# A change to a kernel

A Trainium2 kernel in raw Bass. Each change is traced through the code before it is run; then its result is given, and at the end why.

## The inputs

From the reference program:

~~~python
kernel_name = 'mk_xattn_ffn_d1_seqx_r8_72e220'
~~~

The reference program's inputs, by name, type and shape:

~~~text
x: float32 [64, 64, 128]
ctx_1024: float32 [64, 64, 128]
mask_BxS2_ff1: float32 [64, 64]
L0_xattn_wq: float32 [128, 128]
L0_xattn_wk: float32 [128, 128]
L0_xattn_wv: float32 [128, 128]
L0_xattn_ln_gamma: float32 [128]
L0_xattn_ln_beta: float32 [128]
L0_xattn_dense_w: float32 [128, 128]
L0_xattn_dense_b: float32 [128]
L0_ffn_ln1_g: float32 [128]
L0_ffn_ln1_b: float32 [128]
L0_ffn_ln2_g: float32 [128]
L0_ffn_ln2_b: float32 [128]
L0_ffn_Wq: float32 [128, 128]
L0_ffn_bq: float32 [128]
L0_ffn_Wk: float32 [128, 128]
L0_ffn_bk: float32 [128]
L0_ffn_Wv: float32 [128, 128]
L0_ffn_bv: float32 [128]
L0_ffn_Wp: float32 [128, 128]
L0_ffn_bp: float32 [128]
L0_ffn_gate_W: float32 [128, 8]
L0_ffn_gate_b: float32 [8]
L0_ffn_exp_W1: float32 [8, 128, 512]
L0_ffn_exp_b1: float32 [8, 512]
L0_ffn_exp_W2: float32 [8, 512, 128]
L0_ffn_exp_b2: float32 [8, 128]
~~~

## The kernel

This version passes the check below. Parts that the changes do not touch are left out, as marked.

~~~python
from contextlib import ExitStack
import concourse.bass as bass
from concourse import mybir
ALU = mybir.AluOpType
ACT = mybir.ActivationFunctionType
AX = mybir.AxisListType
F32 = mybir.dt.float32
F32R = mybir.dt.float32r
BF16 = mybir.dt.bfloat16
U32 = mybir.dt.uint32
I32 = mybir.dt.int32
P = 128
# ... lines 13 to 17 left out
def xattn_attention_moe(nc: bass.Bass, a, out):
    B, S, D = a["x"].shape
    HEADS = 16
    HD = D // HEADS
    TILES = B * S // P
    T = 4
    N = T * P
    GROUPS = TILES // T
    E, _, H = a["L0_ffn_exp_W1"].shape
# ... lines 27 to 32 stand in the diff
    ROW = D + 2
    BLOCKS = (2 * TOKENS + E * (P - 1)) // P
    REGION = TOKENS + P
    SPARE = E * REGION
    RING = 8
    PAIRS = 2 * TOKENS
    assert D == P and BPT == 2 and HG * S == 512
    x_v = a["x"].rearrange("(g t b) s d -> g (b s) t d", t=T, b=BPT)
    ctx_v = a["ctx_1024"].rearrange("(g t b) s d -> g (b s) t d", t=T, b=BPT)
    w2_v = a["L0_ffn_exp_W2"].rearrange("e (c p) d -> e p c d", p=P)
    b1_v = a["L0_ffn_exp_b1"].rearrange("e (c p) -> p e c", p=P)
    em_v = a["mask_BxS2_ff1"].rearrange("(g t b) s -> g (b s) t", t=T, b=BPT)
    out_v = out.rearrange("(g t b) s d -> g (b s) t d", t=T, b=BPT)
    with ExitStack() as ctx:
        def sb(name, shape, dt=F32):
            return ctx.enter_context(nc.sbuf_tensor(name, shape, dt))
        def lanes(name, shape, dt=F32):
            return [sb(f"{name}{u}", shape, dt) for u in LANES]
        def sems(names):
            return [ctx.enter_context(nc.semaphore(n)) for n in names.split()]
        bank = [ctx.enter_context(nc.psum_tensor(f"bank{k}", [P, 512], F32)) for k in range(8)]
        score_bank, probT_bank, pv_bank, front_bank, end_bank = bank[0:2], bank[2], bank[3], bank[4:7], bank[7]
        ident = sb("ident", [P, P])
        ident_bf = sb("ident_bf", [P, P], BF16)
# ... lines 57 to 63 stand in the diff
        ones_col = sb("ones_col", [P, 1])
        ones_r = sb("ones_r", [1, P], F32R)
        iota8 = sb("iota8", [P, E])
        region = sb("region", [P, E])
        before = sb("before", [P, P], BF16)
# ... lines 69 to 89 left out
        cols = sb("cols", [P, 8])
# ... lines 91 to 113 left out
        rsv = sb("rsv", [P, T])
        vb = sb("vb", [P, T, D])
        ss = sb("ss", [P, 3 * T])
# ... lines 117 to 125 stand in the diff
        pT = sb("pT", [P, 4, P])
        rden = sb("rden", [P, HEADS])
        yT = w_raw[:, :, :].rearrange("p w d -> p (w d)")
# ... lines 129 to 165 left out
        rows = [sb(f"rows{i}", [P, ROW]) for i in range(RING)]
        hT = lanes("hT", [P, P])
        mid = lanes("mid", [P, CH, P])
        plain = lanes("plain", [P, D])
        back = [sb(f"back{i}", [P, D]) for i in range(4)]
        first = [places[:, i // 2, 2 * (i % 2) + j, :, :] for i in range(GROUPS) for j in range(2)]
        (w_loaded, cT_ps, em2_ok, emb_ok, xpb_ok, xn_ok, kf_ok, out_ok,
         stored, xT_ok, lg_ok, cT_ok, xT_ps, k_ps, qbd_ok, q_ps, vbd_ok, v_ps, qn_ok, qT_ps, kp_ok, vn_ok,
         ks_ps, vp_ok, qr_ok, kv_ps, kvz_ok, qp_ok, au_ps, att_ok, aT_ps, aT_ok, o_ps, h_ok, hT_ps, hT_ok,
# ... lines 175 to 193 stand in the diff
        scattered = sems("scattered0 scattered1")
        w1_loaded = sems("w1_loaded0 w1_loaded1 w1_loaded2 w1_loaded3")
        row_loaded = sems(" ".join(f"row_loaded{i}" for i in range(RING)))
        returned = sems(" ".join(f"returned{i}" for i in range(RING)))
        y_loaded = sems(" ".join(f"y_loaded{i}" for i in range(GROUPS)))
# ... lines 199 to 202 left out
        def t4(ap):
            return ap.rearrange("p (t d) -> p t d", t=T)
        def over_d(ap):
# ... lines 206 to 211 stand in the diff
        weights = [
            (w_raw[:, 0, :], a["L0_xattn_wq"]), (w_raw[:, 1, :], a["L0_xattn_wk"]),
            (w_raw[:, 2, :], a["L0_xattn_wv"]), (w_raw[:, 3, :], a["L0_xattn_dense_w"]),
            (db_raw[:, :], row(a["L0_xattn_dense_b"])),
            (gamma_b[:, :], row(a["L0_xattn_ln_gamma"]).broadcast_to([P, D])),
            (beta_b[:, :], row(a["L0_xattn_ln_beta"]).broadcast_to([P, D])),
            (cols[:, GX], col(a["L0_xattn_ln_gamma"])), (cols[:, BX], col(a["L0_xattn_ln_beta"])),
# ... lines 219 to 257 left out
        with nc.Block() as block:
            @block.sync
            def _(sp):
# ... lines 261 to 269 left out
                sp.dma_start(spare_v, blank[:, :].unsqueeze(1).broadcast_to([P, GROUPS, ROW])).then_inc(moe_loaded, 16)
                for e in range(E):
                    sp.dma_start(w2[:, e, :, :], w2_v[e]).then_inc(moe_loaded, 16)
                    sp.dma_start(b1[:, e, :], b1_v[:, e, :], allow_slow_non_contiguous=True).then_inc(moe_loaded, 16)
# ... lines 274 to 285 left out
                sp.wait_ge(tails_ok, 1)
                for e in range(E):
                    tail = sp.value_load(tail_of[0:1, e:e + 1], min_val=e * REGION, max_val=e * REGION + TOKENS)
                    sp.dma_start(sorted_dram[bass.ds(tail, P), :], blank[:, :]).then_inc(blanked, 16)
                for u in LANES:
                    sp.wait_ge(scattered[u], GROUPS // 2 * 2 * T * 16)
                sp.wait_ge(blanked, E * 16)
                sp.wait_ge(table_ok, 1)
                sp.wait_ge(moe_loaded, (2 * E + 2) * 16)
                def load_block(i, s, expert, place_of):
                    if i >= RING:
                        sp.wait_ge(returned[s], i // RING * 16)
                    sp.dma_start(rows[s][:, :], sorted_dram[bass.ds(place_of, P), :]).then_inc(row_loaded[s], 16)
# ... lines 299 to 317 left out
            def _(pe):
                F0, F1, F2 = front_bank
# ... lines 320 to 327 left out
                def context_T(k, u):
# ... lines 329 to 333 left out
                    transposes(end_bank, c_sb[u]).then_inc(cT_ps, 1)
                def x_T(k):
                    pe.wait_ge(xn_ok, k + 1)
                    pe.wait_ge(cT_ok, k + 1)
                    transposes(end_bank, xn).then_inc(xT_ps, 1)
                def project_k(k):
                    pe.wait_ge(cT_ok, k + 1)
                    if not (isinstance(k, int) and k == 0):
                        pe.wait_ge(kf_ok, k)
                    per_tile(F1, cT, wx[:, 1, :]).then_inc(k_ps, 1)
# ... lines 344 to 350 stand in the diff
                        pe.wait_ge(vbd_ok, k)
                    per_tile(F0, cT, wx[:, 2, :]).then_inc(v_ps, 1)
                def q_T(k):
                    pe.wait_ge(qn_ok, k + 1)
                    transposes(F2, qn).then_inc(qT_ps, 1)
# ... lines 356 to 376 left out
                def linear_attention(k, part):
                    if part == 0:
# ... lines 379 to 382 left out
                        last.then_inc(den_ps, 1)
# ... lines 384 to 386 left out
                def attention_T(k):
                    for part in range(2):
                        pe.wait_ge(att_ok, 2 * k + 1 + part)
# ... lines 390 to 394 left out
                    pe.matmul(t4(F1[:, :]), ones_r[:, :], over_t(db_lo[:, :]), start=False, stop=True,
                              skip_group_check=True)
                def dense(k):
                    pe.wait_ge(aT_ok, 2 * k + 2)
                    for t in range(T):
                        last = pe.matmul(t4(F1[:, :])[:, t, :], xnT[:, t * P:t * P + P], wx[:, 3, :],
                                         start=False, stop=True, skip_group_check=True)
# ... lines 402 to 405 left out
                def project_self(k):
                    pe.wait_ge(hT_ok, k + 1)
                    h = h1T[:, :, :].rearrange("p t n -> p (t n)")
# ... lines 409 to 427 stand in the diff
                              mx[:, n % 2, :].unsqueeze(2).broadcast_to([P, HG, S]),
                              start=False, stop=True, skip_group_check=True).then_inc(sm_ps, 1)
                def probs_T(k, n):
                    pe.wait_ge(p_ok, k * UNITS + (n + 1))
                    for j in range(4):
                        last = pe.transpose(probT_bank[:, j * P:j * P + P], pr[:, n % 2, j * P:j * P + P], ident[:, :])
                    last.then_inc(pT_ps, 1)
                def probs_values(k, u, n):
                    t = n // 2
                    pe.wait_ge(pT_ok, k * UNITS + (n + 1))
                    if n == 0:
                        pe.wait_ge(vbd_ok, k + 1)
                    if n % 2 == 0 and not (isinstance(k, int) and k * T + t == 0):
# ... lines 441 to 447 left out
                def y_T(k, u):
                    pe.wait_ge(y_ok, (k + 1) * T)
                    opened = k + 3
                    pe.wait_ge(xT_ok, min(opened, GROUPS) if isinstance(k, int) else opened)
                    if not (isinstance(k, int) and k == 0):
                        pe.wait_ge(lg_ok, k)
                    transposes(end_bank, y[u]).then_inc(yT_ps, 1)
                def project_out(k):
                    pe.wait_ge(yT_ok, k + 1)
                    per_tile(end_bank, yT, wf[:, 3, :]).then_inc(f_ps, 1)
                def a_T(k, u):
                    pe.wait_ge(a_ok, k + 1)
                    transposes(end_bank, send[u][:, :, 0, 0:D]).then_inc(aT2_ps, 1)
                def gate_logits(k):
# ... lines 462 to 464 left out
                    for t in range(T):
                        last = pe.matmul(lg[:, t, :], hgT[:, t, :], gate_w[:, :], start=False, stop=True,
                                         skip_group_check=True)
                    last.then_inc(lg_ps, 1)
                def ranks(k):
# ... lines 470 to 475 left out
                    for n in range(1, T):
                        pe.matmul(rk[:, n:T, :], ones_bf[:, :], picked[:, 0:T - n, :], start=False, stop=True,
                                  skip_group_check=True)
                    pe.matmul(rk, ones_bf[:, :], over_t(seen_bf[:, :]), start=False, stop=True,
                              skip_group_check=True).then_inc(rank_ps, 1)
# ... lines 481 to 494 left out
                    h_T(k)
                    project_self(k)
# ... lines 497 to 508 stand in the diff
                        probs_values(k, u, n - 1)
                    if prev:
                        if n == 0:
                            y_T(*prev)
                        if n == 1:
                            project_out(prev[0])
# ... lines 515 to 523 stand in the diff
                            linear_attention(nxt[0], 0)
                        if n == 5:
# ... lines 526 to 532 stand in the diff
                        if n == 3:
                            key_sums(nxt[0])
                            key_values(nxt[0])
# ... lines 536 to 548 left out
                def finish(k, u):
# ... lines 550 to 555 left out
                    pe.wait_ge(seen_ok, k + 2)
                    pe.matmul(pv_bank[0:1, 320:320 + E], ones_bf[:, 0:1], seen_bf[:, :], start=True, stop=True)\
                      .then_inc(count_ps, 1)
                pe.wait_ge(consts, 1)
                pe.wait_ge(w_ready, 1)
                schedule(pe, opening, front, slot, finish)
                turned, hidden, result = bank[0:2], (bank[2], bank[4], bank[5], bank[6]), (bank[3], bank[7])
                def rows_T(i, s):
                    pe.wait_ge(row_loaded[s], (i // RING + 1) * 16)
                    if i >= 2:
                        pe.wait_ge(rT_ok, i - 1)
                    pe.transpose(turned[s % 2][:, 0:P], rows[s][:, 0:D], ident[:, :]).then_inc(rT_ps, 1)
                def middle(i, s):
                    pe.wait_ge(rT_ok, i + 1)
                    pe.wait_ge(w1_loaded[s % 4], (i // 4 + 1) * 16)
                    if i >= 2:
                        pe.wait_ge(mid_ok, CH * (i - 1))
                    for c in range(CH):
                        last = pe.matmul(hidden[2 * (s % 2) + c // 2][:, c % 2 * P:c % 2 * P + P],
                                         w1[s % 4][:, c * P:c * P + P], hT[s % 2][:, :], start=True, stop=True)
                        if c % 2:
                            last.then_inc(mid_ps, 1)
                def output(i, s, expert):
                    if i >= 2:
                        pe.wait_ge(y2_ok, i - 1)
# ... lines 581 to 592 left out
                pe.wait_ge(table_ok, 1)
                pe.wait_ge(moe_loaded, (2 * E + 2) * 16)
# ... lines 595 to 601 left out
            def _(act):
                A = nc.scalar.activation
                F0, F1, F2 = front_bank
                def copy_cT(k):
# ... lines 606 to 608 left out
                    nc.scalar.copy(cT[:, :], end_bank[:, :]).then_inc(cT_ok, 1)
                def copy_xT(k):
# ... lines 611 to 613 left out
                    nc.scalar.copy(xnT[:, :], end_bank[:, :]).then_inc(xT_ok, 1)
                def squares(k):
                    for w, src, ready in ((1, F1, k_ps), (0, F2, q_ps), (2, F0, v_ps)):
                        act.wait_ge(ready, k + 1)
                        A(sq[:, w, :], src[:, :], ACT.Square).then_inc(sq_ok, 1)
                def q_relu(k):
                    act.wait_ge(qT_ps, k + 1)
                    A(qp[:, :], F2[:, :], ACT.Relu, bias=cols[:, BX], scale=cols[:, GX]).then_inc(qr_ok, 1)
                def copy_aT(k):
                    for part in range(2):
                        act.wait_ge(aT_ps, 2 * k + 1 + part)
                        nc.scalar.copy(
                            xnT[:, part * 256:part * 256 + 256].rearrange("p (b h n) -> p n b h", b=4, n=4),
                            (F2, F0)[part][:, :].rearrange("p (n b x h) -> p n b x h", n=4, b=4, x=2)[:, :, :, 0, :])\
                            .then_inc(aT_ok, 1)
                def square_o(k):
                    act.wait_ge(o_ps, k + 1)
                    A(sq[:, 0, :], F1[:, :], ACT.Square).then_inc(o2_ok, 1)
                def copy_hT(k):
                    act.wait_ge(hT_ps, k + 1)
# ... lines 634 to 645 stand in the diff
                def copy_pT(k, n):
                    act.wait_ge(pT_ps, k * UNITS + (n + 1))
                    if not (isinstance(k, int) and k * UNITS + n == 0):
                        act.wait_ge(pv_ps, k * UNITS + n)
                    nc.scalar.copy(pT[:, :, :], probT_bank[:, :].rearrange("p (j q) -> p j q", j=4)).then_inc(pT_ok, 1)
                def copy_yT(k):
                    act.wait_ge(yT_ps, k + 1)
                    nc.scalar.copy(yT[:, :], end_bank[:, :]).then_inc(yT_ok, 1)
                def copy_h2T(k):
                    act.wait_ge(aT2_ps, k + 1)
                    A(hgT[:, :, :], t4(end_bank[:, :]), ACT.Identity, bias=cols[:, B2], scale=cols[:, G2])\
# ... lines 657 to 660 left out
                def exp_gap(k):
                    act.wait_ge(dl_ok, k + 1)
                    A(dlt[:, :], dlt[:, :], ACT.Exp).then_inc(e_ok, 1)
# ... lines 664 to 710 left out
                hidden = (bank[2], bank[4], bank[5], bank[6])
                def gelu(i, s, expert):
                    if i >= 2:
                        act.wait_ge(y2_ps, i - 1)
                    for c in range(CH):
                        if c % 2 == 0:
                            act.wait_ge(mid_ps, 2 * i + c // 2 + 1)
                        A(mid[s][:, c, :], hidden[2 * s + c // 2][:, c % 2 * P:c % 2 * P + P], ACT.Gelu,
                          bias=b1[:, bass.ds(expert, 1), c]).then_inc(mid_ok, 1)
                act.wait_ge(table_ok, 1)
                act.wait_ge(moe_loaded, (2 * E + 2) * 16)
# ... lines 722 to 725 left out
            def _(pool):
                G = nc.gpsimd
                steps = [0]
                def step(ins):
                    steps[0] += 1
                    ins.then_inc(setup, 1)
                    pool.wait_ge(setup, steps[0])
                def keep(ap, fill, compare, base, pattern, channel):
                    step(G.affine_select(out=ap, in_=ap, compare_op=compare, fill=fill, base=base,
                                         pattern=pattern, channel_multiplier=channel))
# ... lines 736 to 753 left out
                step(G.iota(block_i[:, :], pattern=[[1, BLOCKS]], base=0, channel_multiplier=0,
                            allow_small_or_imprecise_dtypes=True))
                step(G.memset(ones_bf[:, :], 1.0))
                step(G.memset(before[:, :], 1.0))
                keep(before[:, :], 0.0, ALU.is_gt, 0, [[1, P]], -1)
                step(G.memset(upto[:, :, :], 1.0))
                keep(upto[:, :, :], 0.0, ALU.is_ge, 0, [[1, E], [-1, E]], 0)
# ... lines 761 to 774 stand in the diff
                    return G.tensor_tensor(dst, src, minus_half[:, 0:n], ALU.pow)
                def x_scale(k):
                    pool.wait_ge(x_var, k + 1)
                    inv_sqrt(x_rs[:, :], x_ve[:, :], T).then_inc(x_rstd, 1)
                def x_and_mask(k, u):
                    pool.wait_ge(m_loaded[u], (k // 2 + 1) * 16)
                    G.tensor_tensor(em2[:, :], em[u][:, :], em[u][:, :], ALU.mult).then_inc(em2_ok, 1)
# ... lines 782 to 786 left out
                    G.tensor_tensor(xpb[:, :, :], x_sb[u][:, :, :], over_t(beta_b[:, :]), ALU.add).then_inc(xpb_ok, 1)
# ... lines 788 to 791 left out
                def values(k):
                    pool.wait_ge(vn_ok, k + 1)
                    G.tensor_tensor(vp[:, :, :], vp[:, :, :], over_t(gamma_b[:, :]), ALU.mult).then_inc(value_step, 1)
                    pool.wait_ge(value_step, k + 1)
                    G.tensor_tensor(vp[:, :, :], vp[:, :, :], vb[:, :, :], ALU.add).then_inc(vp_ok, 1)
# ... lines 797 to 800 left out
                    pool.wait_ge(z_var, k + 1)
                    inv_sqrt(rs[:, 0:2 * T], ve[:, 0:2 * T], 2 * T).then_inc(z_rstd, 1)
# ... lines 803 to 817 stand in the diff
                def keep_residual(k, u):
                    pool.wait_ge(xa_ok, k + 1)
                    G.tensor_tensor(acc[:, k, :, :], x1[u][:, :, :], xa[:, :, :], ALU.add).then_inc(res_ok, 1)
# ... lines 821 to 830 left out
                def front(k, u):
# ... lines 832 to 836 left out
                    head_keys(k, u, 1)
                def slot(n, unit, nxt, later, prev, routed):
# ... lines 839 to 846 stand in the diff
                    if n == 0:
                        z_bias(k, u)
                    if later and n == 5:
                        x_scale(later[0])
                    if nxt:
                        if n == 0:
                            x_and_mask(*nxt)
                        if n == 1:
                            qkv_scale(nxt[0])
# ... lines 856 to 864 stand in the diff
                        if n == 6:
                            zh_scale(nxt[0])
                        if n == 7:
                            head_keys(*nxt, 1)
# ... lines 869 to 881 left out
                def send_back(i, s):
                    pool.wait_ge(back_ok, i + 1)
# ... lines 884 to 889 left out
            def _(dve):
                V = nc.vector
                F0, F1, F2 = front_bank
# ... lines 893 to 904 left out
                def x_moments(k, u):
                    dve.wait_ge(x_loaded[u], (k // 2 + 1) * 16)
                    moments(x_sb[u], stats, mv).then_inc(xs_b, 1)
                    dve.wait_ge(xs_b, k + 1)
# ... lines 909 to 914 left out
                def mask_columns(k, u):
                    dve.wait_ge(m_loaded[u], (k // 2 + 1) * 16)
                    V.tensor_tensor(emb[:, :, :], em[u][:, :].unsqueeze(2).broadcast_to([P, T, BPT]),
                                    batch2[:, :].unsqueeze(1).broadcast_to([P, T, BPT]), ALU.mult).then_inc(emb_ok, 1)
                def qkv_sums(k):
                    for n, w in enumerate((1, 0, 2)):
                        own = slice(w * T, w * T + T)
                        dve.wait_ge(sq_ok, 3 * k + 1 + n)
                        V.tensor_reduce(ss[:, own], t4(sq[:, w, :]), AX.X, ALU.add).then_inc(sum_ok, 1)
                        dve.wait_ge(sum_ok, 3 * k + 1 + n)
                        V.tensor_scalar(ve[:, own], ss[:, own], 1.0 / D, EPS_A, ALU.mult, ALU.add).then_inc(ss_ok, 1)
                def qkv_normal(k):
# ... lines 927 to 935 left out
                    V.tensor_tensor(rsv[:, :], rs[:, 2 * T:3 * T], em2[:, :], ALU.mult).then_inc(rsv_ok, 1)
                    dve.wait_ge(rsv_ok, k + 1)
                    V.tensor_tensor(vp[:, :, :], t4(F0[:, :]), over_d(rsv[:, :]), ALU.mult).then_inc(vn_ok, 1)
                    dve.wait_ge(key_step, 2 * k + 2)
                    V.tensor_scalar(kp[:, :, :], kp[:, :, :], 0.0, EPS_K, ALU.max, ALU.add).then_inc(kp_ok, 1)
                    V.tensor_tensor(qn[:, :, :], t4(F2[:, :]), over_d(rs[:, 0:T]), ALU.mult).then_inc(qn_ok, 1)
# ... lines 942 to 957 left out
                def divide(k):
                    dve.wait_ge(den_ps, k + 1)
                    V.tensor_scalar(den[:, :, :], F2[:, 0:2 * S].rearrange("p (f n) -> p f n", f=2),
                                    EPS_K, None, ALU.add).then_inc(den_step, 1)
                    dve.wait_ge(den_step, 2 * k + 1)
                    V.reciprocal(den[:, :, :], den[:, :, :]).then_inc(den_step, 1)
                    dve.wait_ge(den_step, 2 * k + 2)
                    for part in range(2):
                        dve.wait_ge(au_ps, 2 * k + 1 + part)
                        V.tensor_tensor(
                            att[:, part, :].rearrange("p (n e) -> p n e", e=HD),
                            front_bank[part][:, :].rearrange("p (e n) -> p n e", e=HD),
                            den[:, part, :].unsqueeze(2).broadcast_to([P, S, HD]), ALU.mult).then_inc(att_ok, 1)
                def o_sums(k):
                    dve.wait_ge(o2_ok, k + 1)
                    V.tensor_reduce(ss[:, 0:T], t4(sq[:, 0, :]), AX.X, ALU.add).then_inc(osum_ok, 1)
                    dve.wait_ge(osum_ok, k + 1)
                    V.tensor_scalar(ve[:, 0:T], ss[:, 0:T], 1.0 / D, EPS_A, ALU.mult, ALU.add).then_inc(oss_ok, 1)
                def residual(k, u):
# ... lines 977 to 981 left out
                    last.then_inc(og_ok, 1)
                    dve.wait_ge(og_ok, k + 1)
# ... lines 984 to 986 left out
                    moments(x1[u], x1_stats, x1_mv).then_inc(zs_b, 1)
                    dve.wait_ge(zs_b, k + 1)
                    V.tensor_scalar(ve[:, 0:T], x1_mv[:, :, 1], EPS_X, None, ALU.add)
                    V.tensor_scalar(ve[:, T:2 * T], x1_mv[:, :, 1], 1.0 + EPS_X, EPS_X * EPS_X, ALU.mult, ALU.add)\
# ... lines 991 to 993 left out
                    normalize(hn, x1[u], x1_mv, rs[:, T:2 * T]).then_inc(h_ok, 1)
                def z_normal(k, u):
# ... lines 996 to 1015 stand in the diff
                        for b in range(BPT):
                            last = V.tensor_tensor(
                                vbd[u][half(odd), :, b, :, odd * (HD + 1):odd * (HD + 1) + HD],
                                F0[half(b), :].rearrange("p (t h o d) -> p t h o d", t=T, o=2, d=HD)[:, :, :, odd, :],
                                bv_b[half(b), :].rearrange("p (h o d) -> p h o d", o=2, d=HD)[:, :, odd, :]
# ... lines 1021 to 1027 stand in the diff
                                    AX.X, ALU.max).then_inc(mx_ok, 1)
                def attended(k, u, n):
                    t = n // 2
                    pv = pv_bank[:, 0:HG * 4 * (HD + 1)].rearrange("p (h b o c) -> p h b o c", h=HG, b=BPT, o=2)
                    dve.wait_ge(pv_ps, k * UNITS + (n + 1))
                    V.reciprocal(rden[:, :].rearrange("p (h o) -> p h o", o=2), pv[:, :, 0, :, HD]).then_inc(rden_ok, 1)
                    dve.wait_ge(rden_ok, k * T + (t + 1))
                    for b in range(BPT):
                        last = V.tensor_tensor(
                            y[u][half(b), t, :].rearrange("p (h o d) -> p h o d", h=HG, o=2), pv[half(b), :, b, :, 0:HD],
                            rden[half(b), :].rearrange("p (h o) -> p h o", o=2).unsqueeze(3)
                            .broadcast_to([S, HG, 2, HD]), ALU.mult)
                    last.then_inc(y_ok, 1)
                def project_out(k, u):
                    dve.wait_ge(f_ps, k + 1)
                    dve.wait_ge(zb_ok, k + 1)
                    if not (isinstance(k, int) and k == 0):
                        dve.wait_ge(res_ok, k)
                    V.tensor_tensor(xa[:, :, :], t4(end_bank[:, :]), zed[u][:, :, :], ALU.add).then_inc(xa_ok, 1)
                    dve.wait_ge(xa_ok, k + 1)
                    moments(xa, e_stats, e_mv).then_inc(as_b, 1)
                    dve.wait_ge(as_b, k + 1)
                    V.tensor_scalar(e_ve[:, :], e_mv[:, :, 1], EPS_X, None, ALU.add).then_inc(a_var, 1)
                def a_normal(k, u):
                    dve.wait_ge(a_rstd, k + 1)
# ... lines 1053 to 1059 left out
                def top_two(k):
# ... lines 1061 to 1063 left out
                    last.then_inc(top_ok, 1)
                    dve.wait_ge(top_ok, k + 1)
# ... lines 1066 to 1068 left out
                    last.then_inc(topi_ok, 1)
                def gates(k, u):
                    dve.wait_ge(topi_ok, k + 1)
                    V.tensor_copy(topf[:, :, :], topi[:, :, 0:2]).then_inc(gate_step, 1)
                    dve.wait_ge(e_ok, k + 1)
                    V.tensor_scalar(wgt[:, 2, :], dlt[:, :], 1.0, None, ALU.add).then_inc(gate_step, 1)
                    dve.wait_ge(gate_step, 4 * k + 1)
# ... lines 1076 to 1078 left out
                    last.then_inc(gate_step, 1)
                    dve.wait_ge(gate_step, 4 * k + 2)
                    V.reciprocal(send_w[u][:, :, 0], wgt[:, 2, :]).then_inc(gate_step, 1)
                    dve.wait_ge(gate_step, 4 * k + 3)
                    V.tensor_tensor(picked[:, :, :], hot[:, 0, :, :], hot[:, 1, :, :], ALU.add).then_inc(picked_ok, 1)
                    dve.wait_ge(gate_step, 4 * k + 4)
                    V.tensor_tensor(send_w[u][:, :, 1], send_w[u][:, :, 0], dlt[:, :], ALU.mult)
                    V.tensor_copy(send_i[u], row0[:, :, :])
                def slots(k, u):
# ... lines 1088 to 1090 left out
                    V.tensor_reduce(added[:, :], picked[:, :, :].rearrange("p t e -> p e t"), AX.X, ALU.add).then_inc(slot_step, 1)
                    V.tensor_scalar(row0[:, :, :], row0[:, :, :], float(N), None, ALU.add)
                    dve.wait_ge(rank_ok, k + 1)
                    V.tensor_tensor(hot[:, :, :, :].rearrange("p j t e -> p j (t e)"),
                                    hot[:, :, :, :].rearrange("p j t e -> p j (t e)"),
                                    rank[:, :, :].rearrange("p t e -> p (t e)").unsqueeze(1).broadcast_to([P, 2, T * E]),
                                    ALU.mult).then_inc(slot_step, 1)
                    dve.wait_ge(slot_step, 4 * k + 2)
                    V.tensor_tensor(seen[:, :], seen[:, :], added[:, :], ALU.add).then_inc(slot_step, 1)
                    V.tensor_reduce(slot_f[:, :, :].rearrange("p j t -> p (j t)"),
                                    hot[:, :, :, :].rearrange("p j t e -> p (j t) e"), AX.X, ALU.add).then_inc(slot_step, 1)
# ... lines 1102 to 1117 left out
                    unit0_keys(k, u)
                    queries(k, u)
                def slot(n, unit, nxt, later, prev, routed):
# ... lines 1121 to 1129 stand in the diff
                    if n % 2 == 0 and n:
                        attended(k, u, n - 1)
                    if n == 0:
# ... lines 1133 to 1160 left out
                    if nxt and n == 7:
                        h_normal(*nxt)
                    if n == UNITS - 1:
# ... lines 1164 to 1169 stand in the diff
                        if n == 5:
                            o_sums(nxt[0])
                        if n == 7:
# ... lines 1173 to 1182 left out
                def then(n):
                    dve.wait_ge(table, n)
                def block_table():
                    dve.wait_ge(count_ps, 1)
                    V.tensor_tensor(tail_of[:, :], pv_bank[0:1, 320:320 + E], region[0:1, :], ALU.add).then_inc(tails_ok, 1)
                    V.tensor_tensor(full[:, :, :], pv_bank[0:1, 320:320 + E].unsqueeze(2).broadcast_to([1, E, T * GROUPS]),
                                    steps128[:, :].unsqueeze(1).broadcast_to([1, E, T * GROUPS]), ALU.is_gt).then_inc(table, 1)
                    then(1)
                    V.tensor_reduce(n_blocks[:, :], full[:, :, :], AX.X, ALU.add).then_inc(table, 1)
                    then(2)
                    V.tensor_tensor(part_sum[:, :, :], n_blocks[:, :].unsqueeze(1).broadcast_to([1, E, E]), upto[:, :, :],
                                    ALU.mult).then_inc(table, 1)
                    V.tensor_scalar(jump[:, :], n_blocks[:, :], -float(P), float(REGION), ALU.mult, ALU.add).then_inc(table, 1)
                    then(4)
                    V.tensor_reduce(last_block[:, :], part_sum[:, :, :], AX.X, ALU.add).then_inc(table, 1)
                    then(5)
                    V.tensor_tensor(past[:, :, :], block_i[:, :].unsqueeze(2).broadcast_to([1, BLOCKS, E]),
                                    last_block[:, :].unsqueeze(1).broadcast_to([1, BLOCKS, E]), ALU.is_ge).then_inc(table, 1)
                    then(6)
                    V.tensor_reduce(block_e[:, :], past[:, :, :], AX.X, ALU.add).then_inc(table, 1)
                    V.tensor_tensor(jumped[:, :, :], past[:, :, :], jump[:, :].unsqueeze(1).broadcast_to([1, BLOCKS, E]),
                                    ALU.mult).then_inc(table, 1)
                    then(8)
                    V.tensor_scalar(expert_of[:, :], block_e[:, :], float(E - 1), None, ALU.min)
                    V.tensor_reduce(block_r[:, :], jumped[:, :, :], AX.X, ALU.add).then_inc(table, 1)
                    then(9)
                    V.scalar_tensor_tensor(out=row_of[:, :], in0=block_i[:, :], scalar=float(P), in1=block_r[:, :],
                                           op0=ALU.mult, op1=ALU.add).then_inc(table_ok, 1)
                V.memset(seen[:, :], 0.0)
# ... lines 1212 to 1218 stand in the diff
                    for odd in range(2):
                        at = odd * (HD + 1) + HD
                        V.memset(vbd[u][half(odd), :, :, :, at:at + 1], 1.0)
                dve.wait_ge(w_loaded, 16 * len(weights))
                dve.wait_ge(consts, 1)
                V.tensor_reduce(w_sum[:, :], w_raw[:, :, :], AX.X, ALU.add)
                V.tensor_reduce(db_sum[:, :], db_raw[:, :], AX.X, ALU.add)
                V.tensor_scalar(neg_ident[:, :], ident[:, :], -1.0, None, ALU.mult).then_inc(centred, 1)
                dve.wait_ge(centred, 1)
                V.tensor_scalar(w_sum[:, :], w_sum[:, :], -1.0 / D, None, ALU.mult)
                V.tensor_scalar(db_sum[:, :], db_sum[:, :], -1.0 / D, None, ALU.mult).then_inc(centred, 1)
                dve.wait_ge(centred, 2)
                V.tensor_tensor(wx[:, :, :], w_raw[:, :, :], w_sum[:, :].unsqueeze(2).broadcast_to([P, 4, D]), ALU.add)
                V.tensor_scalar(db_row[:, :], db_raw[:, :], db_sum[:, :], None, ALU.add).then_inc(centred, 1)
                dve.wait_ge(centred, 3)
                V.tensor_copy(db_hi[:, :], db_row[:, :]).then_inc(centred, 1)
                dve.wait_ge(centred, 4)
                V.tensor_tensor(db_lo[:, :], db_row[:, :], db_hi[:, :].bitcast(F32), ALU.subtract).then_inc(w_ready, 1)
                schedule(dve, opening, front, slot, finish)
                block_table()
                turned, result = bank[0:2], (bank[3], bank[7])
                def turn(i, s):
                    dve.wait_ge(rT_ps, i + 1)
                    if i >= 2:
                        dve.wait_ge(mid_ps, 2 * i - 2)
                    V.tensor_scalar(hT[s % 2][:, :], turned[s % 2][:, 0:P], cols[:, G2], cols[:, B2], ALU.mult, ALU.add)\
                        .then_inc(rT_ok, 1)
                def weigh(i, s, expert):
                    dve.wait_ge(y2_ps, i + 1)
                    V.tensor_tensor(plain[s % 2][:, :], result[s % 2][:, 0:D],
                                    b2[:, bass.ds(expert, 1), :].rearrange("p o d -> p (o d)"), ALU.add).then_inc(y2_ok, 1)
                    dve.wait_ge(y2_ok, i + 1)
                    if i >= 4:
                        dve.wait_ge(returned[(i - 4) % RING], ((i - 4) // RING + 1) * 16)
                    V.tensor_scalar(back[s % 4][:, :], plain[s % 2][:, :], rows[s][:, D + 1:D + 2], None, ALU.mult)\
                        .then_inc(back_ok, 1)
                dve.wait_ge(moe_loaded, (2 * E + 2) * 16)
# ... lines 1256 to 1262 left out
                for g in range(GROUPS):
                    dve.wait_ge(y_loaded[g], 32)
                    dve.wait_ge(res_ok, g + 1)
                    V.tensor_tensor(acc[:, g, :, :], acc[:, g, :, :], first[2 * g], ALU.add).then_inc(half_ok, 1)
                    dve.wait_ge(half_ok, g + 1)
# ... lines 1268 to 1288 left out
~~~

## The check

Each version is built for the chip and then run in the instruction-level simulator with its race detector on. The run must end, and the outputs must be finite and agree with the reference within bounds. A version can fail by a data race, a semaphore race, a deadlock, NaN or inf, wrong values, a read of memory that it has not written, or a refusal by the build. The simulator fills memory that was never written with NaN and refuses most reads of bytes that still belong to an earlier tile. The race detector takes semaphore waits and drains, with what follows from them, as order. Queue order serves between TensorE's matmuls and transposes, except in the row-tile case below; on another engine it does not order a compute instruction's write after an earlier compute instruction's read, whatever the distance. It also counts as data races, when nothing orders them, two engines on one PSUM bank and 32-partition quadrant, reads included; two matmuls from different row tiles of one tiling mode into one bank and quadrant; and two Pool instructions in which different Q7 cores both read or both write the same 16 partitions, the cores being counted from each operand's start partition. A wait on an engine's compute instruction covers its earlier compute instructions. Most reads of SBUF or PSUM bytes last written under another tensor's name are refused, padding included.

## Change 1, to the kernel above

~~~diff
--- before.py
+++ after.py
@@ -27,6 +27,8 @@
     CH = H // P
     BPT = P // S
     HG = HEADS // 2
+    HR = HEADS // 4
+    ROWS = HR * HD
     UNITS = 2 * T
     SCALE = float(HD) ** -0.5
     TOKENS = B * S
@@ -57,7 +59,7 @@
         neg_ident = sb("neg_ident", [P, P], F32R)
         causal = sb("causal", [P, S], BF16)
         head16 = sb("head16", [P, HEADS])
-        head8 = sb("head8", [P, HG])
+        head4 = sb("head4", [P, HR])
         batch2 = sb("batch2", [P, BPT])
         minus_half = sb("minus_half", [P, 3 * T])
         ones_row = sb("ones_row", [1, P])
@@ -117,9 +119,9 @@
         kvz = sb("kvz", [P, T, BPT, HD + 1, 32])
         x1 = lanes("x1", [P, T, D])
         h1T = sb("h1T", [P, T, P])
-        kb = lanes("kb", [P, 2, T * S])
-        qbd = lanes("qbd", [P, 2, T, P])
-        km = lanes("km", [P, HG, S])
+        kb = lanes("kb", [P, N])
+        qs = lanes("qs", [P, N])
+        km = lanes("km", [P, BPT, HR, S])
         vbd = lanes("vbd", [P, T, BPT, HG, 2 * (HD + 1)])
         mx = sb("mx", [P, 2, HG], F32R)
         pr = sb("pr", [P, 2, 512])
@@ -175,19 +177,19 @@
          kf_ps, qf_ps, vf_ps, km0_ok, km_ok, s_ps, mx_ok, sm_ps, p_ok, pT_ps, pT_ok, y_ok, pv_ps, yT_ps, yT_ok,
          f_ps, a_ok, aT2_ps, h2T_ok, lg_ps, consts, w_ready, res_ok, mid_ps, y2_ps, sq_ok, o2_ok, dl_ok, e_ok, mid_ok, setup, x_var, x_rstd, x1_ok,
          ss_ok, qkv_rstd, value_step, oss_ok, o_rstd, z_var, z_rstd, z_ok, zb_ok, a_var, a_rstd, xa_ok, xs_b,
-         sum_ok, rsv_ok, den_ps, key_step, den_step, osum_ok, og_ok, zs_b, kb0_ok, rden_ok, as_b, top_ok, topi_ok, gate_step, zeroed, centred,
+         sum_ok, rsv_ok, den_ps, key_step, den_step, osum_ok, og_ok, zs_b, rden_ok, as_b, top_ok, topi_ok, gate_step, zeroed, centred,
          picked_ok, copied_ok, rank_ps, rank_ok, slot_step, slot_ok, seen_ok, blank_ok,
-         count_ps, table, table_ok, moe_loaded, rT_ps, rT_ok, y2_ok, back_ok, half_ok, tails_ok, blanked) = sems(
+         count_ps, table, table_ok, moe_loaded, rT_ps, rT_ok, y2_ok, back_ok, half_ok, tails_ok, blanked, s0_ps) = sems(
             "w_loaded cT_ps em2_ok emb_ok xpb_ok xn_ok kf_ok out_ok stored "
             "xT_ok lg_ok cT_ok xT_ps k_ps qbd_ok q_ps vbd_ok v_ps qn_ok qT_ps kp_ok vn_ok ks_ps vp_ok qr_ok "
             "kv_ps kvz_ok qp_ok au_ps att_ok aT_ps aT_ok o_ps h_ok hT_ps hT_ok kf_ps qf_ps vf_ps km0_ok km_ok "
             "s_ps mx_ok sm_ps p_ok pT_ps pT_ok y_ok pv_ps yT_ps yT_ok f_ps a_ok aT2_ps h2T_ok lg_ps consts "
             "w_ready res_ok mid_ps y2_ps sq_ok o2_ok "
             "dl_ok e_ok mid_ok setup x_var x_rstd x1_ok ss_ok qkv_rstd value_step oss_ok o_rstd z_var z_rstd "
-            "z_ok zb_ok a_var a_rstd xa_ok xs_b sum_ok rsv_ok den_ps key_step den_step osum_ok og_ok zs_b kb0_ok "
+            "z_ok zb_ok a_var a_rstd xa_ok xs_b sum_ok rsv_ok den_ps key_step den_step osum_ok og_ok zs_b "
             "rden_ok as_b top_ok topi_ok gate_step zeroed centred "
             "picked_ok copied_ok rank_ps rank_ok slot_step slot_ok seen_ok blank_ok "
-            "count_ps table table_ok moe_loaded rT_ps rT_ok y2_ok back_ok half_ok tails_ok blanked")
+            "count_ps table table_ok moe_loaded rT_ps rT_ok y2_ok back_ok half_ok tails_ok blanked s0_ps")
         c_loaded = sems("c_loaded0 c_loaded1")
         x_loaded = sems("x_loaded0 x_loaded1")
         m_loaded = sems("m_loaded0 m_loaded1")
@@ -206,6 +208,11 @@
             return ap.unsqueeze(2).broadcast_to([P, ap.shape[1], D])
         def over_t(ap):
             return ap.unsqueeze(1).broadcast_to([ap.shape[0], T, ap.shape[1]])
+        def masked_keys(eng, u, t):
+            return eng.tensor_tensor(
+                km[t % 2][:, :, :, :],
+                kb[u][:, t * P:t * P + P].rearrange("p (b s) -> p b s", b=BPT).unsqueeze(2).broadcast_to([P, BPT, HR, S]),
+                head4[:, :].unsqueeze(1).unsqueeze(3).broadcast_to([P, BPT, HR, S]), ALU.mult)
         def half(b):
             return slice(b * S, b * S + S)
         G1, B1, G2, B2, BQ, BK, GX, BX = (slice(i, i + 1) for i in range(8))
@@ -344,7 +351,7 @@
                 def project_q(k):
                     pe.wait_ge(xT_ok, k + 1)
                     if not (isinstance(k, int) and k == 0):
-                        pe.wait_ge(qbd_ok, 2 * k)
+                        pe.wait_ge(qbd_ok, k)
                     per_tile(F2, xnT, wx[:, 0, :]).then_inc(q_ps, 1)
                 def project_v(k):
                     if not (isinstance(k, int) and k == 0):
@@ -409,19 +416,31 @@
                     pe.matmul(F1[:, :], wf[:, 1, :], h, start=True, stop=True).then_inc(kf_ps, 1)
                     pe.matmul(F2[:, :], wf[:, 0, :], h, start=True, stop=True).then_inc(qf_ps, 1)
                     per_tile(F0, h, wf[:, 2, :]).then_inc(vf_ps, 1)
-                def scores(k, u, n):
-                    if n == 0:
-                        pe.wait_ge(qbd_ok, 2 * k + 1)
+                def part_scores(k, u, t, i):
+                    part = slice(i * HR * S, (i + 1) * HR * S)
+                    for b in range(BPT):
+                        for g in range(2):
+                            r = slice((2 * g + i) * ROWS, (2 * g + i + 1) * ROWS)
+                            last = pe.matmul(score_bank[g][half(b), part],
+                                             qs[u][r, t * P + b * S:t * P + b * S + S],
+                                             km[t % 2][r, b, :, :], start=False, stop=True,
+                                             skip_group_check=True)
+                    return last
+                def first_scores(k, u, t):
+                    if t == 0:
+                        pe.wait_ge(qbd_ok, k + 1)
                         pe.wait_ge(km0_ok, k + 1)
                     else:
-                        if n == 1:
-                            pe.wait_ge(qbd_ok, 2 * k + 2)
-                        pe.wait_ge(km_ok, k * (UNITS - 1) + n)
-                    bank_n = score_bank[n % 2]
-                    pe.matmul(bank_n[:, :], ident_bf[:, :], causal[:, :].unsqueeze(1).broadcast_to([P, HG, S]),
-                              start=True, stop=False)
-                    pe.matmul(bank_n[:, :], qbd[u][:, n % 2, n // 2, :], km[n % 2][:, :, :],
-                              start=False, stop=True).then_inc(s_ps, 1)
+                        pe.wait_ge(km_ok, k * (T - 1) + t)
+                    if not (isinstance(k, int) and k * T + t == 0):
+                        pe.wait_ge(p_ok, k * UNITS + 2 * t)
+                    for g in range(2):
+                        pe.matmul(score_bank[g][:, :], ident_bf[:, :],
+                                  causal[:, :].unsqueeze(1).broadcast_to([P, HG, S]), start=True, stop=True)
+                    part_scores(k, u, t, 0).then_inc(s0_ps, 1)
+                def other_scores(k, u, t):
+                    pe.wait_ge(s0_ps, k * T + t + 1)
+                    part_scores(k, u, t, 1).then_inc(s_ps, 1)
                 def subtract_max(k, n):
                     pe.wait_ge(mx_ok, k * UNITS + (n + 1))
                     pe.matmul(score_bank[n % 2][:, :], neg_ident[:, :],
@@ -497,12 +516,15 @@
                 def slot(n, unit, nxt, later, prev, routed):
                     k, u = unit
                     if n == 0:
-                        scores(k, u, 0)
-                    subtract_max(k, n)
-                    if n + 1 < UNITS:
-                        if not (isinstance(k, int) and k * UNITS + n == 0):
-                            pe.wait_ge(p_ok, k * UNITS + n)
-                        scores(k, u, n + 1)
+                        first_scores(k, u, 0)
+                        if nxt:
+                            project_k(nxt[0])
+                        other_scores(k, u, 0)
+                        if nxt:
+                            project_q(nxt[0])
+                    if n % 2 == 0:
+                        subtract_max(k, n)
+                        subtract_max(k, n + 1)
                     if routed and n == 4:
                         ranks(routed[0])
                     if n >= 1:
@@ -515,9 +537,6 @@
                         if n == 6:
                             gate_logits(prev[0])
                     if nxt:
-                        if n == 0:
-                            project_k(nxt[0])
-                            project_q(nxt[0])
                         if n == 3:
                             q_T(nxt[0])
                         if n == 4:
@@ -526,7 +545,11 @@
                             attention_T(nxt[0])
                     if later and n == 7:
                         context_T(*later)
+                    if n % 2 and n + 1 < UNITS:
+                        first_scores(k, u, n // 2 + 1)
                     probs_T(k, n)
+                    if n % 2 and n + 1 < UNITS:
+                        other_scores(k, u, n // 2 + 1)
                     if nxt:
                         if n == 0:
                             project_v(nxt[0])
@@ -634,12 +657,7 @@
                     A(h1T[:, :, :], t4(F0[:, :]), ACT.Identity, bias=cols[:, B1], scale=cols[:, G1]).then_inc(hT_ok, 1)
                 def keys(k, u):
                     act.wait_ge(kf_ps, k + 1)
-                    for g in range(2):
-                        for b in range(BPT):
-                            last = A(kb[u][half(b), g, :].rearrange("p (t s) -> p t s", t=T),
-                                     F1[half(g), :].rearrange("p (t b s) -> p t b s", t=T, b=BPT)[:, :, b, :],
-                                     ACT.Identity, bias=cols[half(g), BK])
-                        last.then_inc((kb0_ok, kf_ok)[g], 1)
+                    A(kb[u][:, :], F1[:, :], ACT.Identity, bias=cols[:, BK]).then_inc(kf_ok, 1)
                 def exp_scores(k, n):
                     act.wait_ge(sm_ps, k * UNITS + (n + 1))
                     A(pr[:, n % 2, :], score_bank[n % 2][:, :], ACT.Exp).then_inc(p_ok, 1)
@@ -761,14 +779,16 @@
                 step(G.memset(causal[:, :], 0.0))
                 step(G.memset(batch2[:, :], 0.0))
                 step(G.memset(head16[:, :], 1.0))
-                step(G.memset(head8[:, :], 1.0))
+                step(G.memset(head4[:, :], 1.0))
                 keep(head16[:, :], 0.0, ALU.is_ge, 0, [[-HD, HEADS]], 1)
                 keep(head16[:, :], 0.0, ALU.is_ge, HD - 1, [[HD, HEADS]], -1)
                 for b in range(BPT):
                     keep(causal[half(b), :], MASKED, ALU.is_ge, 0, [[-1, S]], 1)
-                    keep(head8[half(b), :], 0.0, ALU.is_ge, 0, [[-HD, HG]], 1)
-                    keep(head8[half(b), :], 0.0, ALU.is_ge, HD - 1, [[HD, HG]], -1)
                     step(G.memset(batch2[half(b), b:b + 1], 1.0))
+                for r in range(4):
+                    own = slice(r * ROWS, (r + 1) * ROWS)
+                    keep(head4[own, :], 0.0, ALU.is_ge, 0, [[-HD, HR]], 1)
+                    keep(head4[own, :], 0.0, ALU.is_ge, HD - 1, [[HD, HR]], -1)
                 step(G.memset(kvz[:, :, :, :, :], 0.0))
                 G.memset(xpb[:, 0, 0:1], 0.0).then_inc(consts, 1)
                 def inv_sqrt(dst, src, n):
@@ -803,15 +823,12 @@
                 def z_bias(k, u):
                     pool.wait_ge(z_ok, k + 1)
                     G.tensor_tensor(zed[u][:, :, :], zed[u][:, :, :], over_t(bp_b[:, :]), ALU.add).then_inc(zb_ok, 1)
-                def head_keys(k, u, n):
-                    if n == 1:
+                def head_keys(k, u, t):
+                    if t == 1:
                         pool.wait_ge(kf_ok, k + 1)
-                    if not (isinstance(k, int) and k * UNITS + n < 2):
-                        pool.wait_ge(s_ps, k * UNITS + (n - 1))
-                    t = n // 2
-                    G.tensor_tensor(km[n % 2][:, :, :],
-                                    kb[u][:, n % 2, t * S:t * S + S].unsqueeze(1).broadcast_to([P, HG, S]),
-                                    head8[:, :].unsqueeze(2).broadcast_to([P, HG, S]), ALU.mult).then_inc(km_ok, 1)
+                    if not (isinstance(k, int) and k * T + t < 2):
+                        pool.wait_ge(s_ps, k * T + t - 1)
+                    masked_keys(G, u, t).then_inc(km_ok, 1)
                 def a_scale(k):
                     pool.wait_ge(a_var, k + 1)
                     inv_sqrt(e_rs[:, :], e_ve[:, :], T).then_inc(a_rstd, 1)
@@ -839,8 +856,8 @@
                     k, u = unit
                     if routed and n == 5:
                         scatter_waits(*routed)
-                    for unit_n in {0: (2,), 1: (3,), 3: (6,), 4: (7,)}.get(n, ()):
-                        head_keys(k, u, unit_n)
+                    if n == 3:
+                        head_keys(k, u, 3)
                     if prev and n == 3:
                         a_scale(prev[0])
                         keep_residual(*prev)
@@ -856,9 +873,7 @@
                         if n == 2:
                             values(nxt[0])
                     if n == 1:
-                        head_keys(k, u, 4)
-                    if n == 2:
-                        head_keys(k, u, 5)
+                        head_keys(k, u, 2)
                     if nxt:
                         if n == 5:
                             o_scale(nxt[0])
@@ -996,20 +1011,13 @@
                     dve.wait_ge(z_rstd, k + 1)
                     normalize(zed[u], x1[u], x1_mv, rs).then_inc(z_ok, 1)
                 def unit0_keys(k, u):
-                    dve.wait_ge(kb0_ok, k + 1)
+                    dve.wait_ge(kf_ok, k + 1)
                     if not (isinstance(k, int) and k == 0):
-                        dve.wait_ge(s_ps, k * UNITS - 1)
-                    V.tensor_tensor(km[0][:, :, :], kb[u][:, 0, 0:S].unsqueeze(1).broadcast_to([P, HG, S]),
-                                    head8[:, :].unsqueeze(2).broadcast_to([P, HG, S]), ALU.mult).then_inc(km0_ok, 1)
+                        dve.wait_ge(s_ps, k * T - 1)
+                    masked_keys(V, u, 0).then_inc(km0_ok, 1)
                 def queries(k, u):
                     dve.wait_ge(qf_ps, k + 1)
-                    for g in range(2):
-                        for b in range(BPT):
-                            last = V.tensor_scalar(
-                                qbd[u][half(b), g, :, b * S:b * S + S],
-                                F2[half(g), :].rearrange("p (t b s) -> p t b s", t=T, b=BPT)[:, :, b, :],
-                                cols[half(g), BQ], SCALE, ALU.add, ALU.mult)
-                        last.then_inc(qbd_ok, 1)
+                    V.tensor_scalar(qs[u][:, :], F2[:, :], cols[:, BQ], SCALE, ALU.add, ALU.mult).then_inc(qbd_ok, 1)
                 def self_values(k, u):
                     dve.wait_ge(vf_ps, k + 1)
                     for odd in range(2):
@@ -1021,7 +1029,7 @@
                                 .unsqueeze(1).broadcast_to([S, T, HG, HD]), ALU.add)
                     last.then_inc(vbd_ok, 1)
                 def score_max(k, n):
-                    dve.wait_ge(s_ps, k * UNITS + (n + 1))
+                    dve.wait_ge(s_ps, k * T + (n // 2 + 1))
                     if not (isinstance(k, int) and k * UNITS + n < 2):
                         dve.wait_ge(sm_ps, k * UNITS + (n - 1))
                     V.tensor_reduce(mx[:, n % 2, :], score_bank[n % 2][:, :].rearrange("p (h k) -> p h k", h=HG),
@@ -1121,9 +1129,8 @@
                     k, u = unit
                     if n == 0:
                         score_max(k, 0)
+                        score_max(k, 1)
                         self_values(k, u)
-                    if n + 1 < UNITS:
-                        score_max(k, n + 1)
                     if routed and n == 4:
                         dve.wait_ge(pv_ps, k * UNITS + n)
                         slots(*routed)
@@ -1164,6 +1171,9 @@
                         attended(k, u, n)
                     if prev and n == 7:
                         gates(*prev)
+                    if n % 2 and n + 1 < UNITS:
+                        score_max(k, n + 1)
+                        score_max(k, n + 2)
                     if nxt:
                         if n == 3:
                             key_values(nxt[0])
@@ -1212,7 +1222,6 @@
                 V.memset(seen_bf[:, :], 0.0).then_inc(seen_ok, 1)
                 V.memset(ones_r[:, :].bitcast(F32), 1.0)
                 for u in LANES:
-                    V.memset(qbd[u][:, :, :, :], 0.0)
                     V.memset(vbd[u][:, :, :, :, :], 0.0).then_inc(zeroed, 1)
                 dve.wait_ge(zeroed, 2)
                 for u in LANES:
~~~

### Trace

**Step 1. Hunks in order.**
- Constants: HR = 16/4 = 4, HD = 8, ROWS = 32, S = 64, N = 512, T = 4, UNITS = 8.
- `head8` [P,8] becomes `head4` [P,4].
- `kb` becomes [P,512], `qbd` becomes `qs` [P,512], and `km` becomes [P,2,4,64].
- Semaphores: `kb0_ok` goes and `s0_ps` comes, in both the tuple and the string.
- New helper `masked_keys`.
- `project_q` waits `qbd_ok` k instead of 2k.
- `scores` splits into `first_scores` and `other_scores`, over score banks 0 and 1. `s_ps` now counts tiles.
- - PE slot reordered: in slot 0 scores and `project_k/q` move up, in odd slots the next tile's scores stand around `probs_T`, and two `subtract_max` run per even slot.
- ACT `keys` becomes one instruction.
- Pool setup builds `head4`. `head_keys` goes per tile, at slots 1, 3 and 7.
- - DVE: `unit0_keys`, `queries` and `score_max` change, and so do the places of `score_max`. The `qbd` memset is removed.

**Step 2. Names, sizes and the semaphore list.** Does the unpacking still match? `kb0_ok` leaves between `zs_b` and `rden_ok` in both lists, and `s0_ps` ends both. `kb` and `km` keep their bytes: 2 KiB each per partition per lane. `qs` takes 2 KiB where `qbd` took 4, so space shrinks.

**Step 3. Is `head4` right?** Each `own` is 32 partitions from 0, 32, 64 or 96. The first `keep` holds p − 8h ≥ 0 and the second holds 7 + 8h − p ≥ 0, with p counted inside the slice, as the removed `head8` lines counted it inside a half. So row 32r+p carries 1 at h = p//8. Every write of `head4` goes through `step`, which waits for its own increment, so no two of them overlap. The last setup instruction raises `consts`, which DVE awaits before its schedule.

**Step 4. Do the scores compute the same thing?** `qs` column t·128+b·64+s is that token, because `h1T` is flattened as "(t n)". The matmul takes lhsT `qs[r, ...]` [32,64] and rhs `km[t%2][r, b, :, :]` [32,4,64]. It writes `score_bank[g][half(b), i*256:...]`.
- For g=1, i=0 the rows are 64..95, heads 8..11, bank 1, columns 0..255.
- For g=1, i=1 the rows are 96..127, heads 12..15, columns 256..511.

So bank g holds heads 8g..8g+7 for both batches, query b·64+s on its partition. The old block-diagonal product gave that same layout. Biases `cols[:, BK]` and `cols[:, BQ]` with SCALE stay on the same d rows.

**Step 5. Accumulation.** The mask matmul has start=True over 128 partitions × 512 columns, so it clears and then sets every bit of the bank. The eight part matmuls and `subtract_max` use start=False, so they add. The Trainium skill's PSUM page says a matmul without the first flag accumulates where the bit is set. There is one start per bank per tile.

**Step 6. Row tiles into one bank.** In part i=0, bank 0 receives row tile 0 for b=0 and b=1, and bank 1 receives row tile 64. In part i=1 they receive 32 and 96. Could 0 and 32 meet in bank 0 on one quadrant? Between them stands `pe.wait_ge(s0_ps, k * T + t + 1)`, raised by the last i=0 matmul, which covers the earlier three. For k=0,t=0 it is 1; for k=1,t=3 it is 8; one increment per tile, so the count is exact. The mask and `neg_ident` matmuls use all 128 rows, a different tiling mode in queue order. From i=1 of tile t to i=0 of tile t+1 there are `mx_ok`, `sm_ps` and the `p_ok` wait. The race closes.

Operand legality: starts 0/32/64/96 for rows and 0/64 for output partitions agree with the TensorE page's rule that the tile position follows start partitions.

**Step 7. Score bank traffic.** `first_scores` for t waits `p_ok` 8k+2t, so both exps of the previous tile have read their banks. DVE's maxima were finished, because `subtract_max` awaited `mx_ok`. `score_max(k, n)` waits `s_ps` 4k+n//2+1: n=0,1 need 4k+1, n=6,7 need 4k+4. That increment sits on the last i=1 matmul, so both banks are complete. While PE subtracts in bank 0, DVE may read bank 1; these are different banks. `mx` reuse waits `sm_ps` 8k+n−1, which is unit n−2.

**Step 8. `pr` and `probT_bank`.** Two subtractions now go early; can `exp_scores` overwrite `pr` before its transpose? Exp 2 needs `sm_ps` from slot 2, and PE issued `probs_T` 0 and 1 before it. A wait on a PE instruction covers earlier ones. `probs_T(n)` follows `probs_values(n-1)`, which awaited `pT_ok`.

**Step 9. `km` and `km_ok`.** Increments come in order t=1 (front or slot 7), t=2 (slot 1), t=3 (slot 3), three per k; PE waits 3k+t. Overwrites:
- t=2 waits `s_ps` 4k+1 (t=0 consumed).
- t=3 waits 4k+2.
- t=1 of k=1 waits 4 (t=3 of k=0).
- `unit0_keys` of k=1 waits 3 (t=2 of k=0).

Each equals the last user of that buffer. `kb` and `qs` alternate lanes, and `kf_ps`/`qf_ps` of k follow PE's scores of k−2, which awaited all `km` writes.

**Step 10. F1 and F2.** `keys` raises `kf_ok` once after reading all of F1; `project_k` waits it. `queries` raises `qbd_ok` once; `project_q` of k+1 waits k+1, so F2 is read. `unit0_keys` now waits `kf_ok` k+1, which covers the whole `kb`.

**Step 11. Can the new order lock?** In slot 0, PE needs `km0_ok` and `qbd_ok` from the front, then `project_k/q`. These need `cT_ok` and `xT_ok` of the next unit before `subtract_max(k, 0)`. `y_T` of slot 0 already needs `xT_ok` through that unit (prev k, `opened = k + 3`) and no `x_T` precedes it in the slot, so `x_T` is issued earlier. Whether ACT copies it before exp 0 stands in lines left out (664 to 710); nothing shown says otherwise.

Slot 1: `first_scores(1)` needs `p_ok` 8k+2, whose subtraction was issued in slot 0. `probs_T(1)`, then `other_scores`, feed DVE's maxima 2 and 3 late in slot 1; PE slot 2 consumes them. Slots 3 and 5 repeat this, with `km_ok` from Pool slots 1 and 3. Pool slot 3 waits `s_ps` 4k+2, from PE slot 1. DVE's `key_values` and `o_sums`, which wait on later PE work, stand after the maxima, so no cycle appears.

**Step 12. `masked_keys` operands and the removed memset.** Output and inputs have three free dimensions [2,4,64], with zero steps only on inputs; `self_values` already has that rank on DVE. All operands are in SBUF from partition 0, legal for Pool. `qs` is fully written by `queries` before use, so no zeroing is needed. `zeroed` still reaches 2 from the `vbd` memsets.

**Step 13. Weighing.** No fault is found in the printed lines. The riskiest new access is two 32-row tiles accumulating into one score bank, closed by `pe.wait_ge(s0_ps, k * T + t + 1)`. The remaining doubt is the earlier `project_q` against the unseen ACT order. The forecast is that it passes.

Verdict before the run: it passes the check (chance of passing: 80 in 100).

### Result

The version passed the check. It also gave the right result on a Trainium2 chip.

## Why change 1 passed

A near version failed with a data race:

~~~text
PsumBankConflict: PSUM bank conflict (core 0): Activation READ(score_banks) and the earlier PE WRITE(score_banks) both use PSUM bank 0, partitions 0-31, and nothing orders them: the earlier instruction is PE instruction #149 and engine Activation is only synchronized with PE instructions through #148.
Prior Instruction I-1625 :  PE Matmult out=[dt.float32@score_banks_set+256:[[1024, 128], [1, 256]]] in=[dt.bfloat16@causal_set:[[64, 128], [0, 4], [1, 64]], dt.bfloat16@ident_bf_set:[[128, 128], [1, 128]]] start_tensor_calc=True stop_tensor_calc=False tile_size=(128, 128) tile_position=(0, 0) 
[cut]
~~~

From that version to this one (the hunks that bear on the fault; 10 others are left out):

~~~diff
--- before.py
+++ after.py
@@ -53,8 +53,6 @@
         def sems(names):
             return [ctx.enter_context(nc.semaphore(n)) for n in names.split()]
-        score_banks = ctx.enter_context(nc.psum_tensor("score_banks", [P, 2, 512], F32))
-        bank = [None, None] + [ctx.enter_context(nc.psum_tensor(f"bank{k}", [P, 512], F32)) for k in range(2, 8)]
-        probT_bank, pv_bank, front_bank, end_bank = bank[2], bank[3], bank[4:7], bank[7]
-        turned = [score_banks[:, i, 0:P] for i in range(2)]
+        bank = [ctx.enter_context(nc.psum_tensor(f"bank{k}", [P, 512], F32)) for k in range(8)]
+        score_bank, probT_bank, pv_bank, front_bank, end_bank = bank[0:2], bank[2], bank[3], bank[4:7], bank[7]
         ident = sb("ident", [P, P])
         ident_bf = sb("ident_bf", [P, P], BF16)
@@ -211,6 +209,4 @@
         def over_t(ap):
             return ap.unsqueeze(1).broadcast_to([ap.shape[0], T, ap.shape[1]])
-        def scores_of(n):
-            return score_banks[:, :, n % 2 * 256:n % 2 * 256 + 256]
         def masked_keys(eng, u, t):
             return eng.tensor_tensor(
@@ -421,27 +417,34 @@
                     pe.matmul(F2[:, :], wf[:, 0, :], h, start=True, stop=True).then_inc(qf_ps, 1)
                     per_tile(F0, h, wf[:, 2, :]).then_inc(vf_ps, 1)
-                def scores(k, u, n):
-                    t, g = n // 2, n % 2
-                    if n == 0:
+                def part_scores(k, u, t, i):
+                    part = slice(i * HR * S, (i + 1) * HR * S)
+                    for b in range(BPT):
+                        for g in range(2):
+                            r = slice((2 * g + i) * ROWS, (2 * g + i + 1) * ROWS)
+                            last = pe.matmul(score_bank[g][half(b), part],
+                                             qs[u][r, t * P + b * S:t * P + b * S + S],
+                                             km[t % 2][r, b, :, :], start=False, stop=True,
+                                             skip_group_check=True)
+                    return last
+                def first_scores(k, u, t):
+                    if t == 0:
                         pe.wait_ge(qbd_ok, k + 1)
                         pe.wait_ge(km0_ok, k + 1)
-                    elif g == 0:
+                    else:
                         pe.wait_ge(km_ok, k * (T - 1) + t)
-                    for i in range(2):
-                        pe.matmul(scores_of(n)[:, i, :], ident_bf[:, :],
-                                  causal[:, :].unsqueeze(1).broadcast_to([P, HR, S]), start=True, stop=False)
-                    for b in range(BPT):
-                        for i in range(2):
-                            r = slice((2 * g + i) * ROWS, (2 * g + i + 1) * ROWS)
-                            last = pe.matmul(scores_of(n)[half(b), i, :], qs[u][r, t * P + b * S:t * P + b * S + S],
-                                             km[t % 2][r, b, :, :], start=False, stop=True)
-                    last.then_inc(s_ps, 1)
+                    if not (isinstance(k, int) and k * T + t == 0):
+                        pe.wait_ge(p_ok, k * UNITS + 2 * t)
+                    for g in range(2):
+                        pe.matmul(score_bank[g][:, :], ident_bf[:, :],
+                                  causal[:, :].unsqueeze(1).broadcast_to([P, HG, S]), start=True, stop=True)
+                    part_scores(k, u, t, 0).then_inc(s0_ps, 1)
+                def other_scores(k, u, t):
+                    pe.wait_ge(s0_ps, k * T + t + 1)
+                    part_scores(k, u, t, 1).then_inc(s_ps, 1)
                 def subtract_max(k, n):
                     pe.wait_ge(mx_ok, k * UNITS + (n + 1))
-                    for i in range(2):
-                        last = pe.matmul(scores_of(n)[:, i, :], neg_ident[:, :],
-                                         mx[:, n % 2, i * HR:i * HR + HR].unsqueeze(2).broadcast_to([P, HR, S]),
-                                         start=False, stop=True, skip_group_check=True)
-                    last.then_inc(sm_ps, 1)
+                    pe.matmul(score_bank[n % 2][:, :], neg_ident[:, :],
+                              mx[:, n % 2, :].unsqueeze(2).broadcast_to([P, HG, S]),
+                              start=False, stop=True, skip_group_check=True).then_inc(sm_ps, 1)
                 def probs_T(k, n):
                     pe.wait_ge(p_ok, k * UNITS + (n + 1))
@@ -514,10 +517,13 @@
                     k, u = unit
                     if n == 0:
-                        scores(k, u, 0)
-                    subtract_max(k, n)
-                    if n + 1 < UNITS:
-                        if not (isinstance(k, int) and k * UNITS + n == 0):
-                            pe.wait_ge(p_ok, k * UNITS + n)
-                        scores(k, u, n + 1)
+                        first_scores(k, u, 0)
+                        if nxt:
+                            project_k(nxt[0])
+                        other_scores(k, u, 0)
+                        if nxt:
+                            project_q(nxt[0])
+                    if n % 2 == 0:
+                        subtract_max(k, n)
+                        subtract_max(k, n + 1)
                     if routed and n == 4:
                         ranks(routed[0])
@@ -543,5 +546,9 @@
                     if later and n == 7:
                         context_T(*later)
+                    if n % 2 and n + 1 < UNITS:
+                        first_scores(k, u, n // 2 + 1)
                     probs_T(k, n)
+                    if n % 2 and n + 1 < UNITS:
+                        other_scores(k, u, n // 2 + 1)
                     if nxt:
                         if n == 0:
@@ -654,5 +661,5 @@
                 def exp_scores(k, n):
                     act.wait_ge(sm_ps, k * UNITS + (n + 1))
-                    A(pr[:, n % 2, :].rearrange("p (i c) -> p i c", i=2), scores_of(n), ACT.Exp).then_inc(p_ok, 1)
+                    A(pr[:, n % 2, :], score_bank[n % 2][:, :], ACT.Exp).then_inc(p_ok, 1)
                 def copy_pT(k, n):
                     act.wait_ge(pT_ps, k * UNITS + (n + 1))
~~~

The weak place is sharing the score banks between PE and ACT, since scores for later units could be issued while earlier exponentials are still reading. In this version each unit keeps one bank: `exp_scores` reads `score_bank[n % 2]`. Both banks are refilled only after `pe.wait_ge(p_ok, k * UNITS + 2 * t)`, which covers both exponentials of the previous tile (2 for k=0, t=1). `subtract_max(k, n + 1)` meanwhile writes the other bank.

The near version spread every unit over both banks: `scores_of(n)` took a 256-column half of each. Its PE slot ran `subtract_max(k, n)`, waited at most for `p_ok` at `k * UNITS + n`, which covers the exponentials only through unit n−1, then opened `scores(k, u, n + 1)`. The message matches: PE #149 is a causal-mask matmul at offset +256, the odd unit's half of bank 0, and ACT is synchronized only through #148, likely the last subtraction that `sm_ps` announces. The columns are disjoint, but the rule goes by bank and quadrant; the PSUM page and the message agree.

A second order matters here. `pe.wait_ge(s0_ps, k * T + t + 1)` separates row tiles 0 and 32 in bank 0, and 64 and 96 in bank 1. What its removal does was not run.

The trace in hindsight. The forecast was right. Step 7 decided it: `p_ok` at 8k+2t puts both exponentials before the refill, which closes the near version's fault. Its line on different banks speaks only of PE and DVE; it does not say that ACT's read of one bank runs beside PE's subtraction in the other. Step 6 closed the row-tile risk that the new 32-row matmuls bring. The closing step named the row-tile order as riskiest; the near run instead exposed the ACT read that step 7 had closed. Step 11 leaned on ACT's unseen schedule, and its `y_T` argument needs `prev`, so it does not cover the first unit. The pass settles that doubt about deadlock for this build.

To carry over. When score matmuls are regrouped over PSUM banks, check for each bank and quadrant, not each column range, that the wait before the next write covers every earlier unit's reader, and that matmuls from different row tiles of one tiling mode into one bank and quadrant are separated by a wait or an explicit drain.
